# A change to a kernel

A Trainium2 kernel in raw Bass. Each change is traced through the code before it is run; then its result is given, and at the end why.

## The inputs

From the reference program:

~~~python
kernel_name = 'mk_gnn_resnorm_d4_gnn_r8_8f13f9'
~~~

The reference program's inputs, by name, type and shape:

~~~text
x: float32 [1250, 512]
src: int32 [21250]
dst: int32 [21250]
edge_type_32: int32 [21250]
edge_type_8: int32 [21250]
edge_weight: float32 [21250]
edge_weight1: float32 [21250, 1]
node_vec1: float32 [1250, 1]
L0_gnn_basis0: float32 [4, 512, 512]
L0_gnn_comp0: float32 [8, 4]
L0_gnn_bias0: float32 [512]
L0_gnn_loop0: float32 [512, 512]
L0_gnn_basis1: float32 [4, 512, 512]
L0_gnn_comp1: float32 [8, 4]
L0_gnn_bias1: float32 [512]
L0_gnn_loop1: float32 [512, 512]
L1_gnn_bases: float32 [8, 512, 512]
L1_gnn_w_comp: float32 [32, 8]
L1_gnn_h_bias: float32 [512]
L2_gnn_W1: float32 [512, 512]
L2_gnn_b1: float32 [512]
L2_gnn_W2: float32 [512, 512]
L2_gnn_b2: float32 [512]
L3_gnn_f_w1: float32 [64, 16]
L3_gnn_f_b1: float32 [16]
L3_gnn_f_w2: float32 [16, 16]
L3_gnn_f_b2: float32 [16]
L3_gnn_s1_w: float32 [4, 16, 512]
L3_gnn_s1_b: float32 [4, 512]
L3_gnn_b1_w: float32 [4, 16, 512]
L3_gnn_b1_b: float32 [4, 512]
L3_gnn_wq: float32 [4, 512, 512]
L3_gnn_bq: float32 [4, 512]
L3_gnn_wk: float32 [4, 512, 512]
L3_gnn_bk: float32 [4, 512]
L3_gnn_wv: float32 [4, 512, 512]
L3_gnn_bv: float32 [4, 512]
L3_gnn_wo: float32 [4, 512, 512]
L3_gnn_bo: float32 [4, 512]
L3_gnn_s2_w: float32 [4, 16, 512]
L3_gnn_s2_b: float32 [4, 512]
L3_gnn_b2_w: float32 [4, 16, 512]
L3_gnn_b2_b: float32 [4, 512]
L3_gnn_m_w1: float32 [4, 512, 512]
L3_gnn_m_b1: float32 [4, 512]
L3_gnn_m_w2: float32 [4, 512, 512]
L3_gnn_m_b2: float32 [4, 512]
~~~

## The kernel

This version passes the check below. Parts that the changes do not touch are left out, as marked.

~~~python
from dataclasses import dataclass
import concourse.bass as bass
from concourse import mybir
F32R = mybir.dt.float32r
F32, I32, BF16, F16 = mybir.dt.float32, mybir.dt.int32, mybir.dt.bfloat16, mybir.dt.float16
ALU = mybir.AluOpType
ACT = mybir.ActivationFunctionType
AX = mybir.AxisListType
ds = bass.ds
DVE = mybir.EngineType.DVE
P = 128
N = 1250
NT = -(-N // P)
NP = NT * P
D = 512
KC = D // P
E = 21250
T = -(-E // (4 * P)) * 4
SLOTS = {"L0a": 8, "L0b": 12, "L1": 11}
PAD_DST = NP - 1
HEADS, BLOCKS = 4, 4
DH = D // HEADS
HALF = NT // 2
# ... lines 24 to 29 left out
SPANS = [(c, min(512, NP - c)) for c in range(0, NP, 512)]
GROUPS = -(-NT // 4)
PER_GROUP = 2
QUERY_GROUPS = NT // PER_GROUP
QUERIES = PER_GROUP * P
PARTS = [(m, n) for m in range(2) for n in range(len(SPANS))]
PIECES_BEFORE = {0: [(3, 5, NT)], 1: [(4, 0, 5)], 2: [(4, 5, NT)]}
# ... lines 37 to 42 stand in the diff
        self.shift, self.nodes, self.tiles = shift, 1 << shift, tiles
        self.unroll = unroll
        self.windows = NP >> shift
        self.groups = T // tiles
        self.steps = -(-(self.groups + self.windows - 1) // unroll) * unroll
        assert self.steps - self.groups <= self.windows
PATH0, PATH1, PATHC = Path(5, 16), Path(4, 13), Path(7, 4, 4)
# ... lines 50 to 55 left out
    def inc(self):
        self.n += 1
        self.semaphore.total += self.unit
        return self.semaphore.sem, self.unit
# ... lines 60 to 65 left out
        self.nc, self.at, self.n = nc, -(-nc.sbuf_base // 64) * 64, 0
# ... lines 67 to 77 left out
        at = self.at
        loaded = self.new(name, shape)
        self.at = at
# ... lines 81 to 86 left out
        self.M = Arena(nc)
        self.semaphores = {}
        self.bank = [nc.alloc_psum_tensor(f"bank{b}", [P, 512], F32) for b in range(8)]
# ... lines 90 to 96 left out
        return self.nc.dram_tensor(name, (NP, D), F32, kind="Internal").ap()
# ... lines 98 to 103 left out
def split_matmul(pe, acc, lhs, rhs, start, stop):
    pe.matmul(acc, lhs[0], rhs[0], start=start, stop=False)
    pe.matmul(acc, lhs[0], rhs[1], start=False, stop=False)
    return pe.matmul(acc, lhs[1], rhs[0], start=False, stop=stop)
def prepare(C):
    nc, A, M = C.nc, C.A, C.M
    pe, act, dve, pool, sp = C.engines
    bank = C.bank
    C.ident = M.new("ident", [P, P])
    C.ones = M.new("ones", [P, P])
    C.zero = M.new("zero", [P, 1])
    C.eps = M.new("eps", [P, 1])
    flag = M.new("unsorted", [1, 1], I32)
    C.stat = M.new("ln_stats", [P, HALF, 6])
    C.mv = M.new("ln_mean_var", [P, HALF, 2])
    C.rstd = M.new("ln_rstd", [P, HALF, 1])
    C.big = M.new("big", [P, 1])
    C.after_small = M.at
    C.window_of_step = {p: M.new("window_of_step", [1, p.steps], I32) for p in (PATH0, PATH1, PATHC)}
    C.after_constants = M.at
    C.iota = iota = M.new("iota", [P, 2 * P])
    C.src_i = {PATH1: M.new("src_index", [P, PATH1.steps], I32)}
    C.place = {PATH1: M.new("place_in_window", [P, PATH1.steps])}
    C.coef = {"L1": M.new("coef_L1", [P, 8, PATH1.steps])}
    C.after_layer1_edges = M.at
    C.src_i[PATH0] = M.new("src_index", [P, PATH0.steps], I32)
    C.place[PATH0] = M.new("place_in_window", [P, PATH0.steps])
    C.place[PATHC] = M.new("place_in_window", [P, PATHC.steps * PATHC.tiles])
    C.src_f = M.new("src_float", [P, PATHC.steps * PATHC.tiles])
    C.coef["L0a"] = M.new("coef_L0a", [P, 4, PATH0.steps])
    C.coef["L0b"] = M.new("coef_L0b", [P, 4, PATH0.steps])
    C.kindT = {p: M.new("types_by_step", [P, len(chunks(p.steps)), P], BF16) for p in (PATH0, PATH1)}
    C.weights = {p: M.new("weights", [P, p.steps]) for p in (PATH0, PATH1)}
    C.ident16 = M.new("ident_16bit", [P, P], BF16)
    C.onehot = M.new("relation_onehot", [P, 2, 4 * P])
    shared = C.landed("comp_in"), C.event("relations_numbered")
    of0 = Coefficients(C, PATH0, 8, [(C.coef["L0a"], "L0_gnn_comp0"), (C.coef["L0b"], "L0_gnn_comp1")], (4, 5), (6, 7), *shared)
    C.of_layer1 = Coefficients(C, PATH1, 32, [(C.coef["L1"], "L1_gnn_w_comp")], (4,), (5, 6), *shared)
    of0.begin()
    C.after_edges = M.at
    iota_i = M.new("iota_int", [P, 2 * P], I32)
    group_i = M.new("group_int", [P, 2], I32)
    group = M.new("group", [P, 2])
# ... lines 147 to 157 left out
    this, after = (M.new(n, [P, 2, P], I32) for n in ("dst_this", "dst_after"))
# ... lines 159 to 178 left out
        for path in (PATH0, PATHC):
# ... lines 180 to 186 left out
    def load_groups(lists, signal):
        for name in ("src", "dst"):
            sp.dma_start(grouped_i[name][0:PATHC.groups], lists[name][0:T * P].rearrange(
                "(t q e) -> t q e", e=P, q=PATHC.tiles)).then_inc(*signal.inc())
# ... lines 191 to 215 left out
    def on_dve_first():
        for p in (PATH0, PATHC):
            dve.memset(ends[p][:], 0).then_inc(*cleared.inc())
        dve.memset(C.ident[:], 0.0).then_inc(*made.inc())
# ... lines 220 to 226 left out
        dve.tensor_copy(group[:], group_i[:]).then_inc(*made.inc())
# ... lines 228 to 231 left out
        dve.tensor_copy(C.ident16[:], C.ident[:]).then_inc(*made.inc())
# ... lines 233 to 235 left out
        for c, rows in chunks(T):
# ... lines 237 to 239 left out
        for c, rows in chunks(T):
# ... lines 241 to 243 left out
        for c, rows in chunks(T):
# ... lines 245 to 250 left out
        for c, rows in chunks(T):
# ... lines 252 to 257 left out
    space = M.at
    M.at = C.after_edges
    C.G0 = M.new("G", [P, PATH0.windows + 1, D])
    C.after_G = M.at
    M.at += 4 * (SLOTS["L0a"] * D + SELECTORS * P + BATCH * PATH0.nodes)
    C.counting = CountBuffers(C)
    C.counting.clear_above(C, C.G0, C.after_edges, space, made(3))
    M.at = space
# ... lines 266 to 275 left out
    def mark_steps(p):
        for c, rows in chunks(p.groups):
# ... lines 278 to 281 left out
        for c, rows in chunks(p.groups):
            for to in (onehot16, onehot):
                if p in to:
                    dve.tensor_tensor(to[p][0:rows, c, :], hit[p][0:rows, c, 1, :], hit[p][0:rows, c, 0, :],
                                      ALU.subtract).then_inc(*hot.inc())
    def convert_edges(names):
# ... lines 288 to 294 left out
        for n in names:
            for c, rows in chunks(T):
                dve.tensor_tensor(parts16[n][0:rows, c, 1, :], whole[n][0:rows, c, :], parts16[n][0:rows, c, 0, :],
                                  ALU.subtract).then_inc(*converted.inc())
    def convert_kinds(p):
        for c, rows in chunks(T):
# ... lines 301 to 339 left out
        C.marked = {PATH0: hot.now()}
        convert_edges(("src", "dst"))
        convert_kinds(PATH0)
        C.converted = {PATH0: converted.now()}
# ... lines 344 to 347 left out
        C.marked[PATHC], C.converted[PATHC] = hot.now(), converted.now()
# ... lines 349 to 353 left out
        C.marked[PATH1], C.converted[PATH1] = hot.now(), converted.now()
# ... lines 355 to 366 left out
        for m, (c, rows, h) in enumerate(parts):
# ... lines 368 to 398 left out
    C.tables_made = taken.now()
    C.counting.clear_below(C, C.G0)
def sort_edges(C, load_edges):
    nc, A, M = C.nc, C.A, C.M
# ... lines 403 to 409 left out
    before = M.new("comes_before", [P, piece])
# ... lines 411 to 417 left out
    counting, placed = C.event("sort_counting"), C.event("sort_placed")
    numbered = C.event("sort_numbered")
    def on_sp():
        row = A["dst"][0:T * P].rearrange("(a n) -> a n", a=1)
        sp.dma_start(all_dst[:], broadcast(row, T * P)).then_inc(*staged_in.inc())
# ... lines 423 to 435 left out
    def on_dve():
# ... lines 437 to 441 left out
        for t in range(T):
# ... lines 443 to 452 left out
            dve.scalar_tensor_tensor(before[:, 0:P], all_f[:, at:at + P], dst[:, t:t + 1], lower[:], ALU.is_equal,
                                     ALU.mult).then_inc(*counting.inc())
# ... lines 455 to 478 left out
class Coefficients:
    def __init__(self, C, path, relations, tables, spread_banks, pick_banks, comp_in, numbered):
        M = C.M
        self.C, self.path, self.relations, self.tables = C, path, relations, tables
# ... lines 483 to 487 left out
        self.cols = self.per * self.nb
# ... lines 489 to 495 left out
        C = self.C
# ... lines 497 to 499 left out
        C, at = self.C, 0
# ... lines 501 to 513 left out
    def block(self):
        C, dve, per, nb = self.C, self.C.dve, self.per, self.nb
        dve.wait_ge(*self.comp_in.now())
        dve.wait_ge(*self.numbered.now())
        dve.scalar_tensor_tensor(
            self.blocks[:], C.iota[:, 0:per].rearrange("p (q b) -> p q b", b=1).to_broadcast([P, per, nb]),
            self.step[:, 0:1], self.comp[:].rearrange("p (q b) -> p q b", q=1).to_broadcast([P, per, nb]),
            ALU.is_equal, ALU.mult).then_inc(*self.numbered.inc())
        self.blocked = self.numbered.now()
    def lay_pickers(self, copy, signal):
        C, groups = self.C, P // self.per
# ... lines 525 to 532 left out
    def spread(self, k):
        C, pe = self.C, self.C.pe
# ... lines 535 to 538 left out
        to = C.bank[self.spread_banks[k % len(self.spread_banks)]]
# ... lines 540 to 545 left out
    def compare(self, k):
        C, dve = self.C, self.C.dve
        cols = len(self.batches[k]) * P
# ... lines 549 to 554 left out
        C, pe = self.C, self.C.pe
# ... lines 556 to 567 left out
    def weigh(self, k):
        C, dve, b = self.C, self.C.dve, self.complete(k)
        first = b * self.per_bank * self.per
# ... lines 571 to 573 left out
        at = 0
        for out, _ in self.tables:
            m = out.shape[1]
            dve.tensor_tensor(
                out[:, :, first:first + n].rearrange("p b s -> p s b"), got[:, :, at:at + m],
                C.weights[self.path][:, first:first + n].rearrange("p (s b) -> p s b", b=1).to_broadcast([P, n, m]),
                ALU.mult).then_inc(*self.weighed.inc())
# ... lines 581 to 598 left out
        k, at = divmod(s, self.PACE)
# ... lines 600 to 604 left out
        k, at = divmod(s, self.PACE)
# ... lines 606 to 609 left out
FIRST_STEPS, BIAS_ROWS = 2, 33
BATCH = 4
SELECTORS = 3 * BATCH
def aggregate(C, path, nb, co, rows, G, slots, ready, free=(), cleared=0, counting=None,
# ... lines 614 to 620 stand in the diff
    if counting:
        grid, same = C.iota[:, 0:path.nodes], M.new("same_node", [P, BATCH, path.nodes])
    else:
        grid = bank[3][:, 0:path.nodes]
        same = bank[3][:, P:P + BATCH * path.nodes].rearrange("p (t n) -> p t n", t=BATCH)
    gathered = [C.landed(f"gathered{u}") for u in range(slots)]
# ... lines 627 to 634 left out
    tiles = [divmod(n, KC) for n in range(NT * KC)]
# ... lines 636 to 640 left out
    def gather(s):
        pool.indirect_dma_start(xs[:, s % slots, :], None, rows, bass.IndirectOffsetOnAxis(
            ap=C.src_i[path][:, s:s + 1], axis=0)).then_inc(*gathered[s % slots].inc())
    def on_pool():
# ... lines 645 to 652 left out
        for s in range(slots, steps):
            pool.wait_ge(*multiplied(s - slots + 1))
# ... lines 655 to 676 left out
    def on_pe():
        for token in ready:
            pe.wait_ge(*token)
        for s in range(steps):
            pe.wait_ge(*gathered[s % slots](s // slots + 1))
            if s % BATCH == 0:
                pe.wait_ge(*selected(s // BATCH + 1))
            if s >= banks:
                pe.wait_ge(*added(s - banks + 1))
            pe.matmul(bank[s % banks][:], sel[:, s % SELECTORS, :], xs[:, s % slots, :], start=True,
                      stop=True).then_inc(*multiplied.inc())
            if counting:
                c, q = divmod(s, PATHC.tiles)
                if q == 0:
                    pe.wait_ge(*hot(c + 1))
# ... lines 692 to 698 stand in the diff
            elif turns_after(s) is not None:
                turn(turns_after(s))
            for work in beside:
                work.beside_on_pe(s)
        if counting:
            pe.wait_ge(*summed(len(SPANS) * PATHC.steps))
        for j in range(NT) if counting else late:
            turn(j)
    def sign(s):
# ... lines 708 to 714 stand in the diff
            act.wait_ge(*token)
        for work in beside:
            work.lay(act.copy, zeroed_act)
        if cleared < path.windows + 1:
            act.copy(G[:, cleared:, :], C.zero[:].rearrange("p (n d) -> p n d", n=1).to_broadcast(
                [P, path.windows + 1 - cleared, D])).then_inc(*zeroed_act.inc())
# ... lines 721 to 730 left out
    def select(i):
        first, n = i * BATCH, min(BATCH, steps - i * BATCH)
        if first >= SELECTORS:
            dve.wait_ge(*multiplied(first - SELECTORS + n))
# ... lines 735 to 742 left out
        at = first % SELECTORS
        dve.tensor_tensor(
# ... lines 745 to 747 left out
            ALU.mult).then_inc(*selected.inc())
    def windows_of(p, first, n):
        return nc.values_load_multi_w_load_instructions(
            C.window_of_step[p][0:1, first:first + n], engines=[DVE], min_val=0, max_val=p.windows,
            skip_runtime_bounds_check_because="a table that the chip has made of sorted nodes")[1]
    def count_one_hot(c):
        if c >= 2:
            dve.wait_ge(*counted(PATHC.tiles * (c - 1)))
        places = C.place[PATHC][:, c * PATHC.tiles:(c + 1) * PATHC.tiles]
        dve.tensor_tensor(
            counting.oh_dst[:, c % 2, :, :],
            C.iota[:, 0:P].rearrange("p (t n) -> p t n", t=1).to_broadcast([P, PATHC.tiles, P]),
# ... lines 760 to 766 stand in the diff
        to = counting.count[:, ds(w, 1), col:col + width].rearrange("p a n -> p (a n)")
        dve.tensor_tensor(to, to, bank[2 + 3 * (c % 2) + m][:, 0:width], ALU.add).then_inc(*summed.inc())
    def on_dve():
        for token in ready:
            dve.wait_ge(*token)
        if not counting:
            dve.tensor_copy(grid, C.iota[:, 0:path.nodes]).then_inc(*laid.inc())
            dve.wait_ge(*laid(1))
        select(0)
        select(1)
        if counting:
            count_one_hot(0)
        if counting:
# ... lines 780 to 809 stand in the diff
    on_act()
    on_pe()
    on_dve()
    M.at = space
    if counting:
        C.count_store = CountStore(C, counting, summed.now())
    over = [multiplied.now()] + ([counted.now()] if counting else [])
    return Turned([taken.now()], taken(HALF * KC), over)
# ... lines 818 to 822 left out
class OwnProduct:
    PACE, FIRST = 15, 4
    def __init__(self, C, end, x, hT, weight, bias, ready):
        self.C, self.end, self.x, self.hT, self.source, self.bias, self.ready = C, end, x, hT, weight, bias, ready
        self.loop_in = C.landed("weights_in")
        self.multiplied, self.added = C.event("product"), C.event("residual_added")
    def lay(self, copy, signal):
        C, sp = self.C, self.C.sp
# ... lines 831 to 836 left out
        sp.dma_start(self.bias_rows[:], broadcast(self.bias, D)).then_inc(*self.loop_in.inc())
    def beside_on_pe(self, s):
        C, pe = self.C, self.C.pe
# ... lines 840 to 854 left out
class CountStore:
    def __init__(self, C, counting, summed):
        self.C, self.count, self.summed = C, counting.count, summed
        self.stored = C.landed("count_stored")
    def row(self, j):
# ... lines 860 to 868 left out
class Norm:
    def __init__(self, C):
        self.C = C
        self.chain, self.measured = C.event("ln_chain"), C.event("ln_measured")
        self.rooted, self.normed = C.event("ln_rooted"), C.event("ln_normed")
    def moments(self, tiles):
        C, dve, chain, n = self.C, self.C.dve, self.chain, len(tiles)
        for j in range(n):
            dve.bn_stats(C.stat[:, j, :], tiles[j]).then_inc(*chain.inc())
# ... lines 878 to 882 left out
        C, dve, chain = self.C, self.C.dve, self.chain
# ... lines 884 to 887 left out
        C, dve = self.C, self.C.dve
# ... lines 889 to 891 left out
        C, act = self.C, self.C.act
        act.wait_ge(*self.measured(time))
        act.activation(C.rstd[:, 0:n, :], C.rstd[:, 0:n, :], ACT.Sqrt).then_inc(*self.rooted.inc())
    def norm(self, tiles, time, free=()):
        C, dve, n = self.C, self.C.dve, len(tiles)
# ... lines 897 to 899 left out
        for j in range(n):
            dve.tensor_scalar(tiles[j], tiles[j], C.mv[:, j, 0:1], C.rstd[:, j, :], ALU.subtract,
                              ALU.mult).then_inc(*self.normed.inc())
class TransposeX:
    def __init__(self, C, x, xT, at):
        self.C, self.x, self.xT, self.at = C, x, xT, at
# ... lines 906 to 908 left out
        C = self.C
        C.count_stored = C.count_store.stored.now()
# ... lines 911 to 913 left out
        C, pe = self.C, self.C.pe
# ... lines 915 to 923 left out
    def on_act(self):
        act = self.C.act
        for j in range(0, NT, 2):
            act.wait_ge(*self.turned(j + 1))
            act.copy(*self.moved(j)).then_inc(*self.by_act.inc())
        act.wait_ge(*self.by_dve(NT // 2))
    def on_dve(self):
        C, dve = self.C, self.C.dve
# ... lines 932 to 935 left out
class Hidden:
    def __init__(self, C, h, hT, rows):
        self.C, self.h, self.hT, self.rows = C, h, hT, rows
# ... lines 939 to 953 left out
        C, pe = self.C, self.C.pe
# ... lines 955 to 964 left out
    def on_act(self, half):
        C, act = self.C, self.C.act
        act.wait_ge(*self.summed(half + 1))
        for j in range(half * HALF, (half + 1) * HALF):
# ... lines 969 to 972 left out
            if j % 2 == 0:
                act.wait_ge(*self.turned(j + 1))
                act.copy(*self.moved(j)).then_inc(*self.by_act.inc())
# ... lines 976 to 987 left out
class ResidualNorm:
    def __init__(self, C, tile, rows, loads=None):
        self.C, self.tile, self.rows, self.loads = C, tile, rows, loads
# ... lines 991 to 1034 left out
        C, dve = self.C, self.C.dve
# ... lines 1036 to 1041 left out
    def on_dve(self, half):
        tiles = [self.tile(j) for j in range(half * HALF, (half + 1) * HALF)]
# ... lines 1044 to 1046 left out
def transform(C, products, bias, turned, ready, epilogue, extra=None, beside=0, other=None):
    M, bank = C.M, C.bank
# ... lines 1049 to 1056 left out
    steps = [(half, m, k) for half in range(2) for m in range(len(products)) for k in range(KC)]
# ... lines 1058 to 1152 left out
        for row in (0, last):
# ... lines 1154 to 1206 left out
        M = C.M
        self.sign_src = M.new("sign_src", [P, PATHC.tiles, NP], BF16)
        self.oh_dst = M.new("onehot_dst", [P, 2, PATHC.tiles, P], BF16)
        self.iota16 = M.new("node_iota_16bit", [P, NP], F16)
# ... lines 1211 to 1214 left out
        self.first = -(-max(used - place, 0) // (4 * D))
# ... lines 1216 to 1238 left out
    nc, A, M = C.nc, C.A, C.M
    pe, act, dve, pool, sp = C.engines
    hidden_rows, x1_rows = C.rows("hidden_rows"), C.rows("x1_rows")
    C.x1_rows = x1_rows
    C.count_rows = nc.dram_tensor("count_rows", (P, NT * NP), F32, kind="Internal").ap()
    G, after_G, counting = C.G0, C.after_G, C.counting
# ... lines 1245 to 1290 left out
class Conditioning:
# ... lines 1292 to 1351 left out
    def bias(self, m):
# ... lines 1353 to 1355 left out
        for n, (c, width) in enumerate(SPANS):
            ins = act.activation(to[0:COND, c:c + width], C.bank[5 + n][0:COND, 0:width], ACT.Identity,
                                 bias=self.fb[:, m:m + 1])
        ins.then_inc(*self.biased.inc())
    def on_act(self, o):
# ... lines 1361 to 1371 left out
        if o == 26:
            act.wait_ge(*self.stacked(2))
            act.copy(self.cond_hi[:], C.condT[:]).then_inc(*self.halved.inc())
    def on_dve(self, o):
        C, dve, chain, ang, turn, sig = self.C, self.C.dve, self.chain, self.ang, self.turn, self.sig
        magic = 1.5 * 2.0 ** 23
        if o == 4:
# ... lines 1379 to 1385 left out
            dve.tensor_scalar(self.kf[:], self.kf[:], 1.0 / 16, None, ALU.mult).then_inc(*chain.inc())
        if o == 5:
            dve.wait_ge(*self.cond_in(5))
            dve.wait_ge(*chain.now())
            dve.tensor_scalar(ang[:], ang[:], self.kf[:], self.quarter[:], ALU.mult, ALU.add).then_inc(*chain.inc())
# ... lines 1391 to 1393 left out
        if o == 7:
            dve.wait_ge(*chain.now())
            dve.tensor_scalar(turn[:], turn[:], magic, None, ALU.subtract).then_inc(*chain.inc())
        if o == 8:
            dve.wait_ge(*chain.now())
            dve.tensor_tensor(ang[:], ang[:], turn[:], ALU.subtract).then_inc(*self.angled.inc())
# ... lines 1400 to 1406 left out
        if o == 14 + NP // GATED:
            dve.wait_ge(*chain.now())
            dve.tensor_tensor(self.hid[:], self.hid[:], sig[:], ALU.mult).then_inc(*self.gated.inc())
        if o == 28:
            dve.wait_ge(*self.halved(1))
            mid = slice(STACK[1], STACK[2])
            dve.tensor_tensor(C.condR[mid, :], C.condT[mid, :], self.cond_hi[mid, :].bitcast(F32),
                              ALU.subtract).then_inc(*chain.inc())
            for rows in (slice(0, STACK[1]), slice(STACK[2], STACKED)):
                dve.tensor_copy(C.condR[rows, :], self.cond_hi[rows, :].bitcast(F32)).then_inc(*chain.inc())
def layer_2(C):
# ... lines 1418 to 1430 left out
    differed, degree = C.event("count_differences"), C.event("degree_chain")
# ... lines 1432 to 1463 left out
    def turn_row(j):
        pe.wait_ge(*differed(2 * (j + 1)))
        for n in range(GROUPS * j, GROUPS * (j + 1)):
            _, i0, many = groups[n]
# ... lines 1468 to 1489 left out
    def turned_to(n):
        j, i0, many = groups[n]
        return (count[:, i0:i0 + many, j * P:(j + 1) * P],
                bank[3 + n % 2][:, 0:many * P].rearrange("p (q n) -> p q n", n=P))
    def on_act():
        for token in C.layer1_done:
            act.wait_ge(*token)
        for i in range(NT + LAG):
            if i < NT:
# ... lines 1499 to 1501 left out
                act.copy(xT[:, i % 2], bank[5 + i % 2][:].rearrange("p (k n) -> p k n", k=KC)).then_inc(*xT_act.inc())
            if 1 <= i <= NT:
                act.wait_ge(*by_w2(i))
                act.copy(z[:, i - 1, :], bank[(7, 0)[(i - 1) % 2]][:]).then_inc(*z_taken.inc())
# ... lines 1506 to 1509 left out
                    if n % 2 == 0:
                        act.wait_ge(*turned(n + 1))
                        act.mul(*turned_to(n), 0.5).then_inc(*turned_act.inc())
# ... lines 1513 to 1523 stand in the diff
        dve.wait_ge(*added.now())
        dve.tensor_tensor(x[:, i, :], x[:, i, :], biases[:, 0, :], ALU.add).then_inc(*degree.inc())
    def on_dve():
        norm.on_dve(1)
        dve.wait_ge(*bias_in(2))
        dve.tensor_tensor(biases[:, 0, :], biases[:, 0, :], biases[:, 1, :], ALU.add).then_inc(*degree.inc())
        dve.wait_ge(*degree(1))
        for i in range(NT + LAG):
# ... lines 1532 to 1535 left out
            if i >= LAG:
                for n in range(GROUPS * (i - LAG), GROUPS * (i - LAG + 1)):
                    if n % 2:
                        dve.wait_ge(*turned(n + 1))
                        dve.tensor_scalar(*turned_to(n), 0.5, None, ALU.mult).then_inc(*turned_dve.inc())
        dve.wait_ge(*degree.now())
        dve.tensor_scalar(C.rdeg[:], C.rdeg[:], 0.5, 1.0, ALU.mult, ALU.max).then_inc(*degree.inc())
        dve.wait_ge(*degree.now())
        dve.reciprocal(C.rdeg[:], C.rdeg[:]).then_inc(*degree.inc())
# ... lines 1545 to 1549 left out
def layer_3(C):
# ... lines 1551 to 1556 left out
    slots = M.new("values_and_heads", [P, HEADS + 1, NP])
    attnT = slots[:, 0:HEADS, :]
    M.at = C.keep2 + 2 * 4 * KC * NP
    V_lo = M.new("value_parts_lo", [P, HEADS + 1, NP], F32R)
# ... lines 1561 to 1572 left out
    V_hi = M.new("value_parts_hi", [P, 2, NP], F32R)
# ... lines 1574 to 1578 left out
    over = M.new("inverse_sums", [P, QUERIES])
# ... lines 1580 to 1583 left out
    prob = M.new("prob", [P, 2, N])
    PT = M.new("probT", [P, 2, 2, NT, QUERIES], F32R)
# ... lines 1586 to 1632 left out
    spread = C.event("row_sums_spread")
    moved_lo = C.event("turned_by_dve")
    turned, moved, attended = C.event("prob_turned"), C.event("probT_moved"), C.event("attended")
    left = C.event("attnT_left")
# ... lines 1637 to 1646 left out
    HID = len(hidden_tiles)
    LAST = 2 * BLOCKS
    def split_weights(src, hi, lo, signal):
        pool.tensor_copy(hi, src).then_inc(*rounded.inc())
        pool.wait_ge(*rounded.now())
        pool.tensor_tensor(lo, src, hi.bitcast(F32), ALU.subtract).then_inc(*signal.inc())
    def clear_modulation(a):
        if a:
            pool.wait_ge(*modulation_split(a))
        if a % 2 == 0 and a:
            pool.wait_ge(*left(QUERY_GROUPS * HEADS * (a // 2)))
# ... lines 1658 to 1667 left out
    def split_modulation(a):
# ... lines 1669 to 1674 left out
        pool.tensor_tensor(modw[lowest], mod_raw[lowest], modw[lowest].bitcast(F32),
                           ALU.subtract).then_inc(*modulation_split.inc())
# ... lines 1677 to 1705 left out
    def root_tile(s, j):
        act.wait_ge(*measured(s * NT + j + 1))
        act.activation(rstds[:, j, :], means[:, j, 1:2], ACT.Sqrt, bias=C.eps[:]).then_inc(*rooted.inc())
    def norm_tile(s, j):
# ... lines 1710 to 1713 left out
        act.activation(xn[j % 2] if s < LAST else normed_x[:, j, :], x[:, j, :], ACT.Identity,
                       bias=shifts[:, j, :], scale=rstds[:, j, :]).then_inc(*normed.inc())
    def round_tile(s, j):
        act.wait_ge(*y_turned(s * NT + j + 1))
        act.copy(yT_new[0][:, :, j * P:(j + 1) * P], turned_tile(j)).then_inc(*y_hi.inc())
# ... lines 1719 to 1722 left out
    def shift_tile(s, j):
# ... lines 1724 to 1726 left out
        dve.scalar_tensor_tensor(shifts[:, j, :], means[:, j, 0:1], -1.0, rstds[:, j, :], ALU.mult,
                                 ALU.mult).then_inc(*shifted.inc())
    def modulate(s, j):
# ... lines 1730 to 1734 left out
        dve.scalar_tensor_tensor(y[:, r, :], bank[2 + 2 * r][:], 1.0, xn[r], ALU.add, ALU.mult).then_inc(*modulated.inc())
        dve.wait_ge(*modulated.now())
        dve.tensor_tensor(y[:, r, :], y[:, r, :], bank[3 + 2 * r][:], ALU.add).then_inc(*modulated.inc())
    def low_tile(s, j):
        cols = slice(j * P, (j + 1) * P)
        dve.wait_ge(*y_hi(s * NT + j + 1))
        dve.tensor_tensor(yT_new[1][:, :, cols], turned_tile(j), yT_new[0][:, :, cols].bitcast(F32),
                          ALU.subtract).then_inc(*y_lo.inc())
# ... lines 1743 to 1746 left out
    def mask_on_act(j):
        if 1 <= j <= NT:
# ... lines 1749 to 1752 left out
            act.activation(missing_columns(b), count_columns(b), ACT.Relu, bias=C.big[:], scale=-NEG).then_inc(*unseen.inc())
# ... lines 1754 to 1756 left out
    def mask_on_dve(j):
# ... lines 1758 to 1761 left out
        if FIRST_MERGE <= j < NT + FIRST_MERGE:
            b = j - FIRST_MERGE
            dve.wait_ge(*logged(b + 1))
            dve.scalar_tensor_tensor(count_columns(b), count_columns(b), DH ** 0.5, missing_columns(b), ALU.mult,
                                     ALU.subtract).then_inc(*mask_made.inc())
    def join_first():
# ... lines 1768 to 1783 left out
        def on_act():
            for j in range(NT + 1):
                if j < NT:
                    act.wait_ge(*measured2(j + 1))
                    act.activation(rstds2[:, j, :], means2[:, j, 1:2], ACT.Sqrt, bias=C.eps[:]).then_inc(*rooted2.inc())
# ... lines 1789 to 1803 left out
        def on_dve():
            for j in range(NT + 1):
# ... lines 1806 to 1818 left out
                if j < NT:
# ... lines 1820 to 1822 left out
                    dve.scalar_tensor_tensor(shifts2[:, j, :], means2[:, j, 0:1], -1.0, rstds2[:, j, :], ALU.mult,
                                             ALU.mult).then_inc(*shifted2.inc())
# ... lines 1825 to 1840 left out
    def join(s):
        i, p = (s - 1) // 2, (s - 1) * NT
        def on_pe():
            if s < LAST:
                pe.wait_ge(*modulation_split(s + 1))
            for j in range(NT):
                if j >= ahead(s):
                    multiply_tile(s, j)
                if s < LAST:
# ... lines 1850 to 1852 left out
                    if j == 2 and s % 2:
                        pe.wait_ge(*left(QUERY_GROUPS * HEADS * (i + 1)))
# ... lines 1855 to 1867 left out
        def on_pool():
            for j in range(NT):
                pool.wait_ge(*lhs_hi(p + j + 1))
                pool.tensor_tensor(lhs_parts[:, j % 2, 1], attnT[:, :, j * P:(j + 1) * P],
                                   lhs_parts[:, j % 2, 0].bitcast(F32), ALU.subtract).then_inc(*lhs_lo.inc())
# ... lines 1873 to 1908 left out
    def part_lhs(s, j):
# ... lines 1910 to 1912 left out
        if s % 2:
            act.wait_ge(*left(QUERY_GROUPS * (HEADS * (i + 1) - 1) + j // PER_GROUP + 1))
        else:
            act.wait_ge(*relued(HID * i + KC * (j // 4 + 1)))
        act.copy(lhs_parts[:, j % 2, 0], attnT[:, :, j * P:(j + 1) * P]).then_inc(*lhs_hi.inc())
# ... lines 1918 to 1975 left out
        on_pool()
        on_pe()
        on_dve()
        on_sp()
# ... lines 1980 to 1997 stand in the diff
    def project_first(i):
        first = 6 * i * HEADS
        def on_pe():
            pe.wait_ge(*queries_keys_split(i * HEADS + 1))
            for u, (m, n) in enumerate(PARTS):
                if u < 2:
                    pe.wait_ge(*values_projected(NT * i + NT - 1 + u))
                if m:
                    pe.wait_ge(*qk_lo(first + u - 3 + 1))
# ... lines 2007 to 2018 left out
    def attention(i):
        def scores(h, t):
# ... lines 2021 to 2024 left out
            for n, (c, width) in enumerate(SEEN):
                if t == 0:
                    pe.wait_ge(*qk_hi(6 * head + len(SPANS) + n + 1))
                    pe.wait_ge(*qk_lo(6 * head + len(SPANS) + n + 1))
                ins = split_matmul(pe, bank[n][:, 0:width], [qk[0, part][:, t * P:(t + 1) * P] for part in range(2)],
                                   [qk[1, part][:, c:c + width] for part in range(2)], True, True)
            ins.then_inc(*scored.inc())
        def turn(h, t):
            g = (i * HEADS + h) * NT + t
            pe.wait_ge(*exped(g + 1))
# ... lines 2035 to 2049 stand in the diff
                pe.wait_ge(*value_parts(head + 1))
                if G >= 2:
                    pe.wait_ge(*left(G - 1))
# ... lines 2053 to 2060 stand in the diff
                    ins = pe.transpose(acc[:, QUERIES + t * P:QUERIES + (t + 1) * P],
                                       rsum[:, h % 2, first + t:first + t + 1].to_broadcast([P, P]), C.ident[:])
                ins.then_inc(*attended.inc())
        def on_pe():
            for h in range(HEADS):
# ... lines 2066 to 2087 left out
                else:
                    multiply_tile(2 * i + 1, 0)
                    turn(h, NT - 1)
                    values_of(h, 3, 5, NT)
                    multiply_tile(2 * i + 1, 1)
# ... lines 2093 to 2100 stand in the diff
            head = i * HEADS + h
            G, at = head * QUERY_GROUPS + t // PER_GROUP, t % PER_GROUP
            act.wait_ge(*turned(head * NT + t + 1))
            if h == 0 and t == PER_GROUP:
# ... lines 2105 to 2110 left out
        def move_lo(h, t):
# ... lines 2112 to 2114 left out
            for of, (hi, lo) in moves(h, t):
                ins = dve.tensor_tensor(lo, of, hi.bitcast(F32), ALU.subtract)
            ins.then_inc(*moved_lo.inc())
        def spread_sums(h, group):
            G = (i * HEADS + h) * QUERY_GROUPS + group
            act.wait_ge(*attended(G + 1))
            if G:
                act.wait_ge(*left(G))
            act.copy(over[:], bank[6 + G % 2][:, QUERIES:2 * QUERIES]).then_inc(*spread.inc())
        def leaving(t):
            return {1: [(1, 3)], 3: [(1, 4)], 5: [(0, 0)], 7: [(0, 1)], 9: [(0, 2)]}.get(t, [])
        def on_act():
            act.wait_ge(*modulation_split(2 * i + 2))
            for h in range(HEADS):
                head = i * HEADS + h
                for t in range(NT):
                    for before, group in leaving(t):
                        if h >= before:
                            spread_sums(h - before, group)
# ... lines 2134 to 2147 left out
                else:
                    move(h, NT - 1)
                    for group in (3, 4):
                        spread_sums(h, group)
# ... lines 2152 to 2154 left out
            dve.wait_ge(*exped(g + 1))
            dve.tensor_scalar(r, r, 0.5, None, ALU.max).then_inc(*normalizing.inc())
            dve.wait_ge(*normalizing.now())
            dve.reciprocal(r, r).then_inc(*inverted.inc())
        def leave(h, group):
            G = (i * HEADS + h) * QUERY_GROUPS + group
            dve.wait_ge(*spread(G + 1))
            dve.tensor_tensor(slots[:, h, group * QUERIES:(group + 1) * QUERIES], bank[6 + G % 2][:, 0:QUERIES],
                              over[:], ALU.mult).then_inc(*left.inc())
        def on_dve():
            dve.wait_ge(*copied(i + 1))
            if i == 0:
                dve.wait_ge(*mask_made(NT))
            for h in range(HEADS):
                head = i * HEADS + h
                for t in range(NT):
                    g, s = head * NT + t, t % 2
                    for before, group in leaving(t):
                        if h >= before:
                            leave(h - before, group)
# ... lines 2175 to 2185 left out
                    dve.tensor_scalar(nmax[:, s:s + 1], rmax[:, s:s + 1], -0.1 * NEG, -scale, ALU.max,
                                      ALU.mult).then_inc(*shift.inc())
# ... lines 2188 to 2237 left out
    def multiply_hidden(i):
        s = 2 * i + 1
        g = s * NT
        first = HID * i
# ... lines 2242 to 2248 stand in the diff
                    pe.wait_ge(*relued(first + u - 4 + 1))
                for k in range(KC):
                    cols = slice(o * P, (o + 1) * P)
                    ins = split_matmul(pe, bank[u % 4][:, 0:width], [inner_hi[:, k, cols], inner_lo[:, k, cols]],
                                       [part[:, k, c:c + width] for part in yT_new], k == 0, k == KC - 1)
                ins.then_inc(*hidden.inc())
                if u < 2:
                    turn_tile(s, NT - 2 + u)
        def on_act():
# ... lines 2258 to 2264 stand in the diff
                if u == 2 * KC - 1:
                    part_lhs(s + 1, 0)
                    part_lhs(s + 1, 1)
        def on_dve():
# ... lines 2269 to 2351 left out
def kernel(**inputs):
# ... lines 2353 to 2372 left out
    A = {n: nc.dram_tensor(f"in_{n}", a.shape, mybir.dt.from_np(a.dtype), kind="ExternalInput").ap()
# ... lines 2374 to 2378 left out
~~~

## The check

Each version is built for the chip and then run in the instruction-level simulator with its race detector on. The run must end, and the outputs must be finite and agree with the reference within bounds. A version can fail by a data race, a semaphore race, a deadlock, NaN or inf, wrong values, a read of memory that it has not written, or a refusal by the build. The simulator fills memory that was never written with NaN and refuses most reads of bytes that still belong to an earlier tile.

## Change 1, to the kernel above

~~~diff
--- before.py
+++ after.py
@@ -37,6 +37,7 @@
 PIECES = {3: [(0, 0, 5)], 4: [(0, 5, NT)], 5: [(1, 0, 5)], 6: [(1, 5, NT)], 7: [(2, 0, 5)], 8: [(2, 5, NT)],
           9: [(3, 0, 5)]}
 SEEN = [(c, min(512, N - c)) for c in range(0, N, 512)]
+SIGNS = [(c, min(512, N + 1 - c)) for c in range(0, N + 1, 512)]
 EDGE_INPUTS = ("src", "dst", "edge_type_8", "edge_type_32", "edge_weight", "edge_weight1")
 class Path:
     def __init__(self, shift, unroll, tiles=1):
@@ -614,7 +615,7 @@
               beside=()):
     nc, M, bank = C.nc, C.M, C.bank
     pe, act, dve, pool, sp = C.engines
-    space, steps, U = M.at, path.steps, path.unroll
+    space, steps = M.at, path.steps
     banks = 2 if counting else 3
     xs = M.new("gathered", [P, slots, D])
     sel = M.new("selector", [P, SELECTORS, P])
@@ -692,7 +693,7 @@
                     if c >= 2:
                         pe.wait_ge(*summed(len(SPANS) * (c - 1)))
                 pe.wait_ge(*signed(s + 1))
-                for m, (col, width) in enumerate(SPANS):
+                for m, (col, width) in enumerate(SIGNS):
                     ins = pe.matmul(bank[2 + 3 * (c % 2) + m][:, 0:width], counting.oh_dst[:, c % 2, q, :],
                                     counting.sign_src[:, q, col:col + width], start=q == 0, stop=q == PATHC.tiles - 1)
                 ins.then_inc(*counted.inc())
@@ -708,7 +709,7 @@
         q = s % PATHC.tiles
         if s >= PATHC.tiles:
             act.wait_ge(*counted(s - PATHC.tiles + 1))
-        act.activation(counting.sign_src[:, q, :], counting.iota16[:], ACT.Sign, bias=C.src_f[:, s:s + 1],
+        act.activation(counting.sign_src[:, q, 0:N + 1], counting.iota16[:, 0:N + 1], ACT.Sign, bias=C.src_f[:, s:s + 1],
                        scale=-1.0).then_inc(*signed.inc())
     def on_act():
         for token in ready:
@@ -760,7 +761,7 @@
             places.rearrange("p (t n) -> p t n", n=1).to_broadcast([P, PATHC.tiles, P]),
             ALU.is_equal).then_inc(*hot.inc())
     def count_add(c, m, w):
-        col, width = SPANS[m]
+        col, width = SIGNS[m]
         dve.wait_ge(*counted((c + 1) * PATHC.tiles))
         if c and m == 0:
             dve.wait_ge(*summed(len(SPANS) * c))
@@ -780,30 +781,30 @@
             dve.wait_ge(*counting.cleared)
         if free:
             dve.wait_ge(*zeroed_pool(1))
+        count_windows = []
         for s in range(steps):
             if s == cleared < path.windows + 1:
                 dve.wait_ge(*zeroed_act(1))
-            if s % U == 0:
-                windows = windows_of(path, s, U)
+            if s % BATCH == 0:
+                windows = windows_of(path, s, min(BATCH, steps - s))
                 if counting:
-                    count_windows = windows_of(PATHC, s // PATHC.tiles, U // PATHC.tiles)
-            if s % BATCH == 0:
+                    count_windows.append(windows_of(PATHC, s // PATHC.tiles, 1)[0])
                 if s // BATCH + 2 < batches:
                     select(s // BATCH + 2)
-                if counting and s // PATHC.tiles + 1 < PATHC.steps:
-                    count_one_hot(s // PATHC.tiles + 1)
+            if counting and s % PATHC.tiles == 2 and s // PATHC.tiles + 1 < PATHC.steps:
+                count_one_hot(s // PATHC.tiles + 1)
             dve.wait_ge(*multiplied(s + 1))
             if s:
                 dve.wait_ge(*added(s))
-            g = G[:, ds(windows[s % U], 1), :].rearrange("p w d -> p (w d)")
+            g = G[:, ds(windows[s % BATCH], 1), :].rearrange("p w d -> p (w d)")
             dve.tensor_tensor(g, g, bank[s % banks][:], ALU.add).then_inc(*added.inc())
             if counting:
                 c, m = divmod(s, PATHC.tiles)
-                if c % PATHC.unroll and m < len(SPANS):
-                    count_add(c - 1, m, count_windows[(c - 1) % PATHC.unroll])
-                if s % U == U - 1:
+                if c and m:
+                    count_add(c - 1, m - 1, count_windows[c - 1])
+                if s == steps - 1:
                     for m in range(len(SPANS)):
-                        count_add(c, m, count_windows[c % PATHC.unroll])
+                        count_add(c, m, count_windows[c])
             for work in beside:
                 work.beside_on_dve(s)
     on_pool()
@@ -1513,11 +1514,11 @@
     def difference(j):
         row = counted[:, j % RING, :]
         dve.wait_ge(*count_in[j % RING](j // RING + 1))
-        dve.tensor_tensor(C.rdeg[:, j:j + 1], row[:, 0:1], row[:, NP - 1:NP], ALU.subtract).then_inc(*degree.inc())
+        dve.tensor_tensor(C.rdeg[:, j:j + 1], row[:, 0:1], row[:, N:N + 1], ALU.subtract).then_inc(*degree.inc())
         dve.wait_ge(*degree.now())
-        dve.tensor_tensor(row[:, 0:NP - 1], row[:, 0:NP - 1], row[:, 1:NP], ALU.subtract).then_inc(*differed.inc())
+        dve.tensor_tensor(row[:, 0:N], row[:, 0:N], row[:, 1:N + 1], ALU.subtract).then_inc(*differed.inc())
         dve.wait_ge(*differed.now())
-        dve.memset(row[:, NP - 1:NP], 0.0).then_inc(*differed.inc())
+        dve.memset(row[:, N:NP], 0.0).then_inc(*differed.inc())
     def add(i):
         dve.wait_ge(*by_w1(i + 1))
         dve.tensor_tensor(x[:, i, :], x[:, i, :], bank[1 + i % 2][:], ALU.add).then_inc(*added.inc())
@@ -1980,18 +1981,18 @@
     def late_turns(i):
         return (1, 3) if i == 0 else (0, 1)
     def project_on_pe(m, n, source):
-        c, width = SPANS[n]
+        c, width = (SPANS, SEEN)[m][n]
         for k in range(KC):
             ins = split_matmul(pe, bank[n][:, 0:width], [hw_hi[:, m, k, :], hw_lo[:, m, k, :]],
                                [part[:, k, c:c + width] for part in source], k == 0, k == KC - 1)
         ins.then_inc(*queries_keys.inc())
     def project_on_act(m, n, nth):
-        c, width = SPANS[n]
+        c, width = (SPANS, SEEN)[m][n]
         act.wait_ge(*queries_keys(nth))
         act.activation(qk[m, 0][:, c:c + width], bank[n][:, 0:width], ACT.Identity,
                        bias=hb[:, m:m + 1]).then_inc(*qk_hi.inc())
     def project_on_dve(m, n, nth):
-        c, width = SPANS[n]
+        c, width = (SPANS, SEEN)[m][n]
         dve.wait_ge(*qk_hi(nth))
         dve.scalar_tensor_tensor(qk[m, 1][:, c:c + width], bank[n][:, 0:width], hb[:, m:m + 1],
                                  qk[m, 0][:, c:c + width].bitcast(F32), ALU.add, ALU.subtract).then_inc(*qk_lo.inc())
@@ -2035,15 +2036,18 @@
             if g:
                 pe.wait_ge(*moved(g))
                 pe.wait_ge(*moved_lo(g))
+            rows = min(P, N - t * P)
             for q in range(NT):
                 width = min(P, N - q * P)
-                ins = pe.transpose(bank[3 + q // 4][0:width, (q % 4) * P:(q % 4 + 1) * P],
-                                   prob[:, t % 2, q * P:q * P + width], C.ident[:])
+                ins = pe.transpose(bank[3 + q // 4][0:width, (q % 4) * P:(q % 4) * P + rows],
+                                   prob[0:rows, t % 2, q * P:q * P + width], C.ident[0:rows, 0:rows])
             ins.then_inc(*turned.inc())
+        def queries_of(group):
+            return min(QUERIES, N - group * QUERIES)
         def values_of(h, group, a, b):
             head = i * HEADS + h
             G = head * QUERY_GROUPS + group
-            first, acc = PER_GROUP * group, bank[6 + G % 2]
+            first, acc, many = PER_GROUP * group, bank[6 + G % 2], queries_of(group)
             if a == 0:
                 pe.wait_ge(*moved(head * NT + first + PER_GROUP))
                 pe.wait_ge(*moved_lo(head * NT + first + PER_GROUP))
@@ -2053,8 +2057,8 @@
             for q in range(a, b):
                 width = min(P, N - q * P)
                 keys = slice(q * P, (q + 1) * P)
-                ins = split_matmul(pe, acc[:, 0:QUERIES], [V_hi[0:width, h % 2, keys], V_lo[0:width, 1 + h, keys]],
-                                   [PT[0:width, G % 2, part, q, :] for part in range(2)], q == 0, q == NT - 1)
+                ins = split_matmul(pe, acc[:, 0:many], [V_hi[0:width, h % 2, keys], V_lo[0:width, 1 + h, keys]],
+                                   [PT[0:width, G % 2, part, q, 0:many] for part in range(2)], q == 0, q == NT - 1)
             if b == NT:
                 pe.wait_ge(*inverted(head * NT + first + PER_GROUP))
                 for t in range(PER_GROUP):
@@ -2093,8 +2097,9 @@
                     values_of(h, 4, 0, NT)
         def moves(h, t):
             G, at = (i * HEADS + h) * QUERY_GROUPS + t // PER_GROUP, t % PER_GROUP
-            cols = slice(at * P, (at + 1) * P)
-            return [(bank[3 + b][:, 0:many * P].rearrange("p (q n) -> p q n", n=P),
+            rows = min(P, N - t * P)
+            cols = slice(at * P, at * P + rows)
+            return [(bank[3 + b][:, 0:many * P].rearrange("p (q n) -> p q n", n=P)[:, :, 0:rows],
                      [PT[:, G % 2, part, 4 * b:4 * b + many, cols] for part in range(2)])
                     for b, many in ((0, 4), (1, 4), (2, 2))]
         def move(h, t):
@@ -2242,7 +2247,7 @@
         def on_pe():
             pe.wait_ge(*inner_split((KC + 1) * (i + 1)))
             for u, (m, o) in enumerate(hidden_tiles):
-                c, width = SPANS[m]
+                c, width = SEEN[m]
                 if o == 0:
                     pe.wait_ge(*y_lo(g + min(4 * m + 4, NT)))
                 if u >= 4:
@@ -2258,7 +2263,7 @@
             act.wait_ge(*bias_in(2 * (i + 1)))
             act.wait_ge(*lhs_lo(g))
             for u, (m, o) in enumerate(hidden_tiles):
-                c, width = SPANS[m]
+                c, width = SEEN[m]
                 act.wait_ge(*hidden(first + u + 1))
                 act.activation(attnT[:, o, c:c + width], bank[u % 4][:, 0:width], ACT.Relu,
                                bias=mb[:, o:o + 1]).then_inc(*relued.inc())
~~~

### Trace

1. The hunks, in order.
- `SIGNS`: new spans over N + 1 = 1251 columns.
- `aggregate` head: drops `U`.
- Count matmul on PE: `SIGNS` widths into `bank[2 + 3 * (c % 2) + m]`, reading `sign_src`.
- `sign`: writes `sign_src[:, q, 0:1251]`.
- `count_add`: `SIGNS` widths into `counting.count`.
- DVE loop: window loads per `BATCH`, `count_one_hot` moved to `s % 4 == 2`, `count_add` re-timed; touches `hot`, `counted`, `summed`, `oh_dst`, banks 2 to 7.
- `difference`: columns 0 and N, memset of `N:NP`.
- `project_on_*`: keys (m = 1) use `SEEN`; `qk`, banks 0 to 2.
- `turn`: transposes `rows` queries into banks 3 to 5.
- `values_of`: writes `acc[:, 0:many]` in banks 6 and 7.
- `moves`: copies `rows` columns into `PT`.
- `multiply_hidden`: `SEEN` widths, banks 0 to 3, `attnT`.

2. Constants. NT = 10, NP = 1280, T = 42·4 = 168. The third span is 256 wide in `SPANS`, 226 in `SEEN`, 227 in `SIGNS`, and all three lists have length 3, so the `len(SPANS)` counts on `summed` hold. PATH0 has windows 40, groups 168, steps ceil(207/16)·16 = 208. PATHC has windows 10, groups 42, steps ceil(51/4)·4 = 52, and 52·4 = 208 agrees. PATH1 has windows 80, steps ceil(247/13)·13 = 247.

3. Does the count matmul read signs that nobody wrote? It reads columns up to 1024 + 227 = 1251, and `sign` writes `0:N + 1`, the same range. `count_add` reads `[:, 0:width]` with the matmul's width. Columns 1251 to 1279 of `count` receive no adds and keep what the clear left; the clear's body is left out. A 227-column fp32 output is 908 bytes, inside one bank.

4. Window loads. For PATH1 the last load is at s = 244 with `min(4, 3)` = 3, reading entries 244 to 246 of 247; `windows[s % BATCH]` uses indices 0 to 2. For PATHC one entry is appended at s = 4c, so `count_windows[c - 1]` and `[c]` exist when used. `count_windows[c-1]` is loaded at s = 4c − 4 and last used at s = 4c + 3, so a few values are live at a time, fewer than the 16 + 4 of the old loads. `U` has no remaining use in the printed lines of `aggregate`.

5. Can the moved DVE work close a cycle with PE? PE at s = 4c waits `hot(c + 1)` and, for c ≥ 2, `summed(3(c − 1))`.
- `hot(c + 1)` comes from `count_one_hot(c)` at DVE step 4c − 2, ahead of that step's `multiplied` wait. It waits `counted(4(c − 1))`, which PE gives at step 4c − 5. For c = 2: DVE step 6 needs `counted(4)`, PE step 3. No cycle.
- `summed(3(c − 1))` needs the adds of chunk c − 2, issued at DVE steps 4c − 3 to 4c − 1 behind `multiplied(4c)`, PE step 4c − 1. For c = 2: DVE steps 5, 6, 7 give `summed` 1, 2, 3. They wait `counted(4)` and `multiplied(8)`; PE issues both before its wait at step 8.
- `select` at step 4i is two batches ahead; its wait `multiplied(first − 12 + n)` at s = 4 is `multiplied(4)`, PE step 3.
- Last trip: c = 51, steps 205 to 207 add chunk 50, then s = 207 adds chunk 51 after `counted(208)`. The total is 51·3 + 3 = 156 = 3·52, matching PE's final wait. `count_one_hot` runs last at s = 202 for c = 51.

6. Ordering of the same accesses. The banks of chunk c are overwritten only after `summed(3(c − 1))`, which covers all reads of chunk c − 2, since adds increment in chunk order. `oh_dst[:, c % 2]` is rewritten after `counted(4(c − 1))`, the last matmuls of chunk c − 2. Repeated adds into one `count` window are held by `summed(len(SPANS) * c)` at m = 0, and m = 1, 2 are issued behind that wait. At s = 207, chunk 51's first add waits `summed(153)`, which chunk 50's last add gives.

7. `difference`. With S(n) the summed sign(src − n), S(0) − S(1250) for src ≤ 1249 is 2 per edge, or 1 where src = 0, the same as S(0) − S(1279). S(n) − S(n + 1) for n < 1250 needs column 1250, which `SIGNS` includes. The old columns 1250 to 1278 differenced to 0 for real sources, and the memset now writes 0 there. How padded edges encode src is left out; PAD_DST = 1279 sends them to a padded row. The memset follows `differed.now()`, and `differed` still rises twice per j, as `differed(2 * (j + 1))` expects.

8. Keys. `scores` reads `qk[1, part][:, c:c + width]` over `SEEN`, exactly what is now written. Queries keep `SPANS`, so `qk[0]` at t = 9 reads written columns up to 1280.

9. `turn` and `moves`. For t ≤ 8, rows = 128 and nothing changes. At t = 9, rows = 98: the input is 98 partitions, the identity 98 × 98, the output `[width, 98]`, all starting at partition 0. `moves` reads `[:, :, 0:98]` per 128-column block, the written columns, into `PT` columns 128 to 225. Partitions 98 to 127 of block q = 9 in bank 5 were read before the change as well; the new read is a subset of it. `values_of` for group 4 has many = 226 and reads `PT[..., 0:226]`, that is 128 + 98 written columns.

10. `leave` is unchanged and reads `bank[6 + G % 2][:, 0:QUERIES]`. For group 4 the matmuls now write only columns 0 to 225. Are columns 226 to 255 unwritten? For head 0, group 4 is G = 4, bank 6, and group 2 (G = 2) wrote `0:256` there earlier. For head 1, G = 9 uses bank 7 after G = 7. The banks are single tensors `bank{b}` for the whole kernel. The Trainium skill, PSUM — Partial Sum Buffer, states that a first matmul clears the written-bits of the bank and leaves the data, which stays readable by VectorE. So the read returns group 2's finite sums. Their writer is ordered: `left(G − 1)` preceded this group, and `spread(G + 1)` follows `attended(G + 1)`. The product with `over` lands in `slots` columns 1250 to 1279, padded nodes, and is finite: `over` is bounded by the `max` with 0.5.

11. `multiply_hidden`. `attnT[:, o, 1250:1280]` is no longer written by the Relu, yet `part_lhs` reads `j * P:(j + 1) * P` for j = 9. Those bytes hold what `leave` wrote under `slots`, the tensor `attnT` views. That write precedes the odd join's reads through `left`, and `lhs_lo(g)` gates the Relu writes. The values are finite and, as columns of the left operand, reach only padded output rows.

12. Do changed padded rows reach real ones? Keys and probabilities stop at N, `V` is read at `0:width`, and the norms work per row. The output store is left out.

13. No step reached a failure. The schedule of steps 5 and 6 closes on counts that match. The riskiest new access is `leave` reading bank columns 226 to 255 after a start matmul that did not write them; it is closed by the earlier `acc[:, 0:many]` with many = 256 in the same bank, ordered by `left(G - 1)`. A smaller risk is a build refusal over window registers or the 98-row transpose. The forecast is a pass.

Verdict before the run: it passes the check (chance of passing: 77 in 100).

### Result

The version passed the check. It also gave the right result on a Trainium2 chip.

## Why change 1 passed

A near version read memory that it had not written, or went out of bounds:

~~~text
RuntimeError: Attempt to read data for sbuf tensor values_and_heads_160_29578 (id: 165) accessed memory that's potentially conflicting with
  - x_by_w2_155_28999 (line 74, 
~~~

From that version to this one:

~~~diff
--- before.py
+++ after.py
@@ -2126,6 +2126,5 @@
             if G:
                 act.wait_ge(*left(G))
-            many = queries_of(group)
-            act.copy(over[:, 0:many], bank[6 + G % 2][:, QUERIES:QUERIES + many]).then_inc(*spread.inc())
+            act.copy(over[:], bank[6 + G % 2][:, QUERIES:2 * QUERIES]).then_inc(*spread.inc())
         def leaving(t):
             return {1: [(1, 3)], 3: [(1, 4)], 5: [(0, 0)], 7: [(0, 1)], 9: [(0, 2)]}.get(t, [])
@@ -2166,7 +2165,6 @@
             G = (i * HEADS + h) * QUERY_GROUPS + group
             dve.wait_ge(*spread(G + 1))
-            first, many = group * QUERIES, queries_of(group)
-            dve.tensor_tensor(slots[:, h, first:first + many], bank[6 + G % 2][:, 0:many], over[:, 0:many],
-                              ALU.mult).then_inc(*left.inc())
+            dve.tensor_tensor(slots[:, h, group * QUERIES:(group + 1) * QUERIES], bank[6 + G % 2][:, 0:QUERIES],
+                              over[:], ALU.mult).then_inc(*left.inc())
         def on_dve():
             dve.wait_ge(*copied(i + 1))
~~~

The weakest place is the last query group, where `queries_of` gives 1250 − 4·256 = 226 columns and the padded columns 1250 to 1279 are still read later. `part_lhs` copies `attnT[:, :, j * P:(j + 1) * P]`, which for j = 9 spans columns 1152 to 1279, and `attnT` is a view of `slots`. After the change the Relu in `multiply_hidden` stops at column 1249, so among the printed lines `leave` alone writes that tail. It keeps full width: `slots[:, h, group * QUERIES:(group + 1) * QUERIES]`.

The near version cut that write to `first:first + many`. Its message names `values_and_heads`, the tensor behind `slots`, in conflict with `x_by_w2`. The reading instruction is not named; it is likely the copy in `part_lhs`, or the subtract in `join` over the same columns.

The rule is the one stated in the check, and the message fits it: bytes not yet written under the new tensor still belong to the earlier one, and reading them is refused.

The price is that `leave` reads 30 PSUM columns that the narrowed matmul skips. Earlier 256-wide groups wrote them in the same bank, and the Trainium skill, PSUM — Partial Sum Buffer, states that a first matmul clears written-bits and leaves data. The chip run gave the right result.

The trace in hindsight. Steps 10 and 11 decided it: the stale bank columns are finite and ordered, and `leave` writes the tail of `slots` that `part_lhs` reads, the write that the near version lost. One aside in step 7 does not hold: it counts an edge with src = 0 as 1, but the kernel halves both `rdeg` and the differenced counts with 0.5, which gives whole counts only if every edge adds 2. The lines that fill `iota16` and `src_f` are left out, and the step's conclusion, that columns 1250 and 1279 give the same difference, stands. Step 13 ranked the PSUM read as riskiest; the near run failed on the SBUF tail of step 11. Step 3 rested on the left-out clear of `count`, step 7 on the left-out encoding of padded edges, step 9 on the left-out body of `move`, step 12 on the left-out output store. The result settles these for the tested inputs, and settles the doubts about window registers and the 98-row transpose, since the build accepted both.

To carry over. When writes are trimmed from the padded width `NP` to the real width `N`, list every reader that still takes whole 128-column tiles and confirm that some write under the same tensor name covers the tail before the first such read.
